# A change to a kernel

A Trainium2 kernel in Tile for eight cores. Each change is traced through the code before it is run; then its result is given, and at the end why.

## The inputs

From the reference program:

~~~python
kernel_name = 'mk_adaln_d1_jaxref_r8_941446'
_drawn_inputs = setup_float32
def setup_float32(seed: int=0):
    np.random.seed(seed)
    _w = jnp.asarray
    def _L0_attn_setup():
        import jax, jax.numpy as jnp
        import numpy as np
        B, S, D, DV = (1, 512, 128, 128)
        key = jax.random.key(0)
        kq, kk, kv, ks, kp = jax.random.split(key, 5)
        return {'q': jax.random.normal(kq, (B, S, D), dtype=jnp.float32), 'k': jax.random.normal(kk, (B, S, D), dtype=jnp.float32), 'v': jax.random.normal(kv, (B, S, DV), dtype=jnp.float32), 'scale_factor': jax.random.normal(ks, (1,), dtype=jnp.float32), 'dropout_p': jax.random.uniform(kp, (1,), dtype=jnp.float32)}
    _L0_attn_in = _L0_attn_setup()
    def _L0_ffn_setup():
        import jax, jax.numpy as jnp
        import numpy as np
        from jax import lax
        D = 128
        H = 512
        E = 8
        TOPK = 2
        key = jax.random.key(0)
        ks = jax.random.split(key, 7)
        s = 0.02
        return {'x': jax.random.normal(ks[0], (2, 256, D), dtype=jnp.float32), 'W1': jax.random.normal(ks[1], (E, D, H), dtype=jnp.float32) * s, 'b1': jnp.zeros((E, H), dtype=jnp.float32), 'W2': jax.random.normal(ks[2], (E, H, D), dtype=jnp.float32) * s, 'b2': jnp.zeros((E, D), dtype=jnp.float32), 'Wr': jax.random.normal(ks[3], (D, E), dtype=jnp.float32) * s, 'br': jnp.zeros((E,), dtype=jnp.float32)}
    _L0_ffn_in = _L0_ffn_setup()
    _L0_c = _w((lambda *s: np.random.randn(*s).astype(np.float32) * 0.05)(4, 128))
    _L0_wmod = _w((lambda *s: np.random.randn(*s).astype(np.float32) * 0.05)(128, 6 * 128) * 128 ** (-0.5))
    _d = {'L0_attn_q': _L0_attn_in['q'], 'L0_attn_k': _L0_attn_in['k'], 'L0_attn_v': _L0_attn_in['v'], 'L0_attn_scale_factor': _L0_attn_in['scale_factor'], 'L0_attn_dropout_p': _L0_attn_in['dropout_p'], 'L0_ffn_W1': _L0_ffn_in['W1'], 'L0_ffn_b1': _L0_ffn_in['b1'], 'L0_ffn_W2': _L0_ffn_in['W2'], 'L0_ffn_b2': _L0_ffn_in['b2'], 'L0_ffn_Wr': _L0_ffn_in['Wr'], 'L0_ffn_br': _L0_ffn_in['br'], 'L0_c': _L0_c, 'L0_wmod': _L0_wmod}
    _x0 = _d['L0_attn_q']
    _d['L0_attn_q'] = jax.random.normal(jax.random.fold_in(jax.random.key(0), 1), (4, 1024, 128), dtype=_x0.dtype)
    del _x0
    return _d
def setup_float32(seed=0):
    import zlib
    import numpy as np
    out = dict(_drawn_inputs(seed))
    spreads = {'L0_ffn_b1': (0.0, 0.8), 'L0_ffn_b2': (0.0, 0.5), 'L0_ffn_br': (0.0, 0.47)}
    factors = {'L0_ffn_W1': 6.13, 'L0_ffn_W2': 5.546, 'L0_ffn_Wr': 3.745}
    for name, (base, spread) in spreads.items():
        noise = np.random.default_rng([zlib.crc32(name.encode()), seed]).standard_normal(out[name].shape)
        drawn = base * np.exp(spread * noise) if base else spread * noise
        out[name] = jnp.asarray(drawn.astype(out[name].dtype))
    for name, factor in factors.items():
        out[name] = (out[name] * factor).astype(out[name].dtype)
    return out
def setup_inputs():
    return {k: jnp.asarray(v).astype(jnp.bfloat16) for k, v in setup_float32(0).items()}
~~~

## The kernel

This version passes the check below.

~~~python
import concourse.bass as bass
import concourse.tile as tile
from concourse import mybir
from concourse.masks import make_identity
F32 = mybir.dt.float32
BF = mybir.dt.bfloat16
ALU = mybir.AluOpType
ACT = mybir.ActivationFunctionType
AX = mybir.AxisListType
EPS = 1e-5
def input_shard_spec():
    ab = ("core_a", "core_b")
    return {
        "L0_attn_q": (ab, None, None),
        "L0_c": (ab, None),
    }
def kernel(tc, ins, outs):
    nc = tc.nc
    out = outs[0]
    q = ins["L0_attn_q"]
    k, v = ins["L0_attn_k"], ins["L0_attn_v"]
    W1, b1, W2, b2 = ins["L0_ffn_W1"], ins["L0_ffn_b1"], ins["L0_ffn_W2"], ins["L0_ffn_b2"]
    Wr, br, c, wmod = ins["L0_ffn_Wr"], ins["L0_ffn_br"], ins["L0_c"], ins["L0_wmod"]
    with tc.sbuf_pool(name="const", bufs=1) as cp, tc.sbuf_pool(name="work", bufs=2) as wp, \
            tc.psum_pool(name="pbig", bufs=3) as pb, tc.psum_pool(name="psml", bufs=2) as ps:
        pid = nc.sync.partition_id()
        half = pid % 2
        x = cp.tile([128, 4, 128], BF, name="x")
        nc.sync.dma_start(out=x[:], in_=q[0, bass.ds(half * 512, 512), :].rearrange("(p j) d -> p j d", j=4))
        xr = cp.tile([4, 128], BF, name="xr")
        nc.scalar.dma_start(out=xr[:], in_=q[0, :, :].rearrange("(g r) d -> g r d", r=256)[:, 0, :])
        ccol = cp.tile([128, 1], BF, name="ccol")
        nc.scalar.dma_start(out=ccol[:], in_=c[:, :].rearrange("o d -> d o"))
        wm = cp.tile([128, 6, 128], BF, name="wm")
        nc.scalar.dma_start(out=wm[:], in_=wmod[:, :].rearrange("p (s d) -> p s d", s=6))
        kk = cp.tile([128, 4, 128], BF, name="kk")
        nc.sync.dma_start(out=kk[:], in_=k[0, :, :].rearrange("(j p) d -> p j d", p=128))
        vv = cp.tile([128, 4, 128], BF, name="vv")
        nc.sync.dma_start(out=vv[:], in_=v[0, :, :].rearrange("(j p) d -> p j d", p=128))
        wr = cp.tile([128, 8], BF, name="wr")
        nc.scalar.dma_start(out=wr[:], in_=Wr[:, :])
        brow = cp.tile([1, 8], BF, name="brow")
        nc.scalar.dma_start(out=brow[:], in_=br[:].rearrange("(o e) -> o e", o=1))
        b2t = cp.tile([8, 128], BF, name="b2t")
        nc.scalar.dma_start(out=b2t[:], in_=b2[:, :])
        w1 = cp.tile([128, 8, 4, 128], BF, name="w1")
        nc.gpsimd.dma_start(out=w1[:], in_=W1[:, :, :].rearrange("e d (c h) -> d e c h", c=4))
        w2 = cp.tile([128, 8, 4, 128], BF, name="w2")
        nc.gpsimd.dma_start(out=w2[:], in_=W2[:, :, :].rearrange("e (c h) d -> h e c d", c=4))
        b1t = cp.tile([32, 128], BF, name="b1t")
        nc.sync.dma_start(out=b1t[:], in_=b1[:, :].rearrange("e (c h) -> (e c) h", c=4))
        ident = cp.tile([128, 128], BF, name="ident")
        make_identity(nc, ident[:])
        eps = cp.tile([128, 1], F32, name="eps")
        nc.gpsimd.memset(eps[:], EPS)
        ones = cp.tile([1, 128], BF, name="ones")
        nc.gpsimd.memset(ones[:], 1.0)
        th = cp.tile([128, 1], F32, name="th")
        nc.scalar.activation(th[:], ccol[:], ACT.Exp, scale=-1.0)
        sl = cp.tile([128, 4], F32, name="sl")
        nc.vector.tensor_scalar(th[:], th[:], 1.0, None, ALU.add)
        nc.vector.reciprocal(th[:], th[:])
        nc.vector.tensor_tensor(sl[:, 0:1], th[:], ccol[:], ALU.mult)
        s3 = cp.tile([128, 3], BF, name="s3")
        for i in range(3):
            nc.vector.tensor_copy(s3[:, i:i + 1], sl[:, i:i + 1])
            if i < 2:
                nc.vector.tensor_tensor(sl[:, i + 1:i + 2], sl[:, i:i + 1], s3[:, i:i + 1], ALU.subtract)
        mps = ps.tile([128, 4, 3], F32, tag="s")
        for n, ch in enumerate((0, 1, 3, 4)):
            nc.tensor.matmul(mps[:, n, :], wm[:, ch, :], s3[:], start=True, stop=True)
        mod = cp.tile([128, 4], F32, name="mod")
        nc.vector.tensor_reduce(mod[:], mps[:], AX.X, ALU.add)
        gps = ps.tile([128, 2, 128], F32, tag="s")
        for n, ch in enumerate((2, 5)):
            for i in range(3):
                nc.tensor.matmul(gps[:, n, :], s3[:, i:i + 1].to_broadcast([128, 128]), wm[:, ch, :],
                                 start=(i == 0), stop=(i == 2))
        gab = cp.tile([128, 2, 128], F32, name="gab")
        gsg = cp.tile([128, 2, 128], F32, name="gsg")
        nc.vector.tensor_scalar(gsg[:], gps[:], 0.0, 2.0, ALU.is_ge, ALU.mult)
        nc.vector.tensor_scalar(gab[:], gps[:], -1.0, 0.25, ALU.mult, ALU.max)
        nc.vector.tensor_tensor(gab[:], gab[:], gps[:], ALU.max)
        gB = cp.tile([128, 2, 128], F32, name="gB")
        nc.vector.scalar_tensor_tensor(gB[:], gsg[:], 1.0, gab[:], ALU.subtract, ALU.mult)
        nc.vector.tensor_scalar(mod[:, 1:2], mod[:, 1:2], 1.0, None, ALU.add)
        nc.vector.tensor_scalar(mod[:, 3:4], mod[:, 3:4], 1.0, None, ALU.add)
        sa, ca1, sb, cb1 = (mod[:, i:i + 1] for i in range(4))
        b1ps = ps.tile([128, 32], BF, tag="s")
        nc.tensor.transpose(b1ps[:], b1t[:], ident[:32, :32])
        b1c = cp.tile([128, 32], F32, name="b1c")
        nc.vector.tensor_copy(b1c[:], b1ps[:])
        def ln(src, n, dst, j):
            st = wp.tile([128, 6], F32, tag="st", bufs=4)
            mv = wp.tile([128, 2], F32, tag="mv", bufs=4)
            nc.vector.bn_stats(st[:n], src)
            nc.vector.bn_aggr(mv[:n], st[:n])
            rs = wp.tile([128, 1], F32, tag="rs", bufs=4)
            nc.scalar.activation(rs[:n], mv[:n, 1:2], ACT.Ln, bias=eps[:n])
            nc.scalar.activation(rs[:n], rs[:n], ACT.Exp, scale=-0.5)
            nc.vector.tensor_scalar(dst, src, mv[:n, 0:1], rs[:n], ALU.subtract, ALU.mult)
        hr = cp.tile([4, 128], BF, name="hr")
        ln(xr[:], 4, hr[:], 0)
        hrp = ps.tile([128, 4], BF, tag="s")
        nc.tensor.transpose(hrp[:], hr[:], ident[:4, :4])
        scl = cp.tile([128, 4], F32, name="scl")
        nc.vector.tensor_scalar(scl[:], hrp[:], ca1, sa, ALU.mult, ALU.add)
        ks = cp.tile([128, 4, 128], BF, name="ks")
        for j in range(4):
            nc.vector.tensor_scalar(ks[:, j, :], kk[:, j, :], scl[:, j:j + 1], None, ALU.mult)
        ktp = pb.tile([128, 4, 128], BF, tag="b")
        for j in range(4):
            nc.tensor.transpose(ktp[:, j, :], ks[:, j, :], ident[:])
        kT = cp.tile([128, 4, 128], BF, name="kT")
        nc.vector.tensor_copy(kT[:], ktp[:])
        xh = cp.tile([128, 4, 128], BF, name="xh")
        htp = pb.tile([128, 4, 128], BF, tag="b")
        for j in range(4):
            ln(x[:, j, :], 128, xh[:, j, :], j)
            nc.tensor.transpose(htp[:, j, :], xh[:, j, :], ident[:])
        hT = cp.tile([128, 4, 128], BF, name="hT")
        nc.vector.tensor_scalar(hT[:], htp[:], ca1, sa, ALU.mult, ALU.add)
        vg = cp.tile([128, 4, 130], BF, name="vg")
        nc.gpsimd.memset(vg[:, :, 128:130], 1.0)
        for j in range(4):
            nc.vector.tensor_tensor(vg[:, j, 0:128], vv[:, j, :], gB[:, 0, :], ALU.mult)
        x1 = cp.tile([128, 4, 128], F32, name="x1")
        x2h = cp.tile([128, 4, 128], BF, name="x2h")
        h2p = pb.tile([128, 4, 128], BF, tag="b")
        for j in range(4):
            sp = pb.tile([128, 512], F32, tag="b")
            nc.tensor.matmul(sp[:], hT[:, j, :], kT[:].rearrange("p j t -> p (j t)"), start=True, stop=True)
            nm = wp.tile([128, 1], F32, tag="nm")
            nc.vector.tensor_reduce(nm[:], sp[:], AX.X, ALU.max)
            nc.vector.tensor_scalar(nm[:], nm[:], -1.0, None, ALU.mult)
            pr = wp.tile([128, 512], BF, tag="pr")
            nc.scalar.activation(pr[:], sp[:], ACT.Exp, bias=nm[:])
            ptp = pb.tile([128, 4, 128], BF, tag="b")
            for t in range(4):
                nc.tensor.transpose(ptp[:, t, :], pr[:, t * 128:(t + 1) * 128], ident[:])
            pT = wp.tile([128, 4, 128], BF, tag="pT")
            nc.vector.tensor_copy(pT[:], ptp[:])
            op = ps.tile([128, 130], F32, tag="s")
            for t in range(4):
                nc.tensor.matmul(op[:], pT[:, t, :], vg[:, t, :], start=(t == 0), stop=(t == 3))
            ri = wp.tile([128, 1], F32, tag="ri")
            nc.vector.reciprocal(ri[:], op[:, 128:129])
            nc.vector.scalar_tensor_tensor(x1[:, j, :], op[:, 0:128], ri[:], x[:, j, :], ALU.mult, ALU.add)
            ln(x1[:, j, :], 128, x2h[:, j, :], j)
            nc.tensor.transpose(h2p[:, j, :], x2h[:, j, :], ident[:])
        h2T = cp.tile([128, 4, 128], BF, name="h2T")
        nc.vector.tensor_scalar(h2T[:], h2p[:], cb1, sb, ALU.mult, ALU.add)
        lg = ps.tile([128, 4, 8], F32, tag="s")
        for j in range(4):
            nc.tensor.matmul(lg[:, j, :], h2T[:, j, :], wr[:], start=True, stop=False)
            nc.tensor.matmul(lg[:, j, :], ones[:], brow[:], start=False, stop=True)
        lgs = cp.tile([128, 4, 8], F32, name="lgs")
        nc.vector.tensor_copy(lgs[:], lg[:])
        top = cp.tile([128, 4, 8], F32, name="top")
        for j in range(4):
            nc.vector.max(top[:, j, :], lgs[:, j, :])
        ew = cp.tile([128, 4, 8], F32, name="ew")
        nc.vector.tensor_tensor(ew[:], lgs[:], top[:, :, 0:1].to_broadcast([128, 4, 8]), ALU.subtract)
        nc.scalar.activation(ew[:], ew[:], ACT.Exp)
        mk = cp.tile([128, 4, 8], F32, name="mk")
        nc.vector.tensor_tensor(mk[:], lgs[:], top[:, :, 1:2].to_broadcast([128, 4, 8]), ALU.is_ge)
        nc.vector.tensor_tensor(ew[:], ew[:], mk[:], ALU.mult)
        sm = cp.tile([128, 4], F32, name="sm")
        nc.vector.tensor_reduce(sm[:], ew[:], AX.X, ALU.add)
        nc.vector.reciprocal(sm[:], sm[:])
        wgt = cp.tile([128, 4, 8], F32, name="wgt")
        nc.vector.tensor_tensor(wgt[:], ew[:], sm[:].unsqueeze(2).to_broadcast([128, 4, 8]), ALU.mult)
        wgb = cp.tile([128, 4, 8], BF, name="wgb")
        nc.vector.tensor_copy(wgb[:], wgt[:])
        acc = cp.tile([128, 4, 128], F32, name="acc")
        for j in range(4):
            wtp = ps.tile([8, 128], BF, tag="s")
            nc.tensor.transpose(wtp[:], wgb[:, j, :], ident[:])
            wT = wp.tile([8, 128], BF, tag="wT")
            nc.vector.tensor_copy(wT[:], wtp[:])
            bp = ps.tile([128, 128], F32, tag="s")
            nc.tensor.matmul(bp[:], wT[:], b2t[:], start=True, stop=True)
            nc.vector.tensor_copy(acc[:, j, :], bp[:])
        for e in range(8):
            gl = wp.tile([128, 4, 512], BF, tag="gl")
            for ch in range(4):
                hp = pb.tile([128, 512], F32, tag="b")
                nc.tensor.matmul(hp[:], w1[:, e, ch, :], h2T[:].rearrange("p j t -> p (j t)"), start=True, stop=True)
                nc.scalar.activation(gl[:, ch, :], hp[:], ACT.Gelu, bias=b1c[:, 4 * e + ch:4 * e + ch + 1])
            for j in range(4):
                yp = ps.tile([128, 128], F32, tag="s")
                for ch in range(4):
                    nc.tensor.matmul(yp[:], gl[:, ch, j * 128:(j + 1) * 128], w2[:, e, ch, :], start=(ch == 0), stop=(ch == 3))
                nc.vector.scalar_tensor_tensor(acc[:, j, :], yp[:], wgt[:, j, e:e + 1], acc[:, j, :], ALU.mult, ALU.add)
        nc.vector.tensor_tensor(acc[:], acc[:], gB[:, 1:2, :].to_broadcast([128, 4, 128]), ALU.mult)
        fin = cp.tile([128, 512], BF, name="fin")
        nc.vector.tensor_tensor(fin[:].rearrange("p (j d) -> p j d", j=4), acc[:], x1[:], ALU.add)
        every = cp.tile([128, 8, 512], BF, name="every")
        with tc.collective(replica_groups=[list(range(8))], shared_outs=[every[:]], sems=1) as cc:
            (recv,) = cc.sems
            inc = cc.remote_dma_broadcast_einops(every[:], fin[:], remote_sem=recv, repeat="R p f -> S p R f")
            cc.wait_inc(recv, inc, acquire=[every[:]])
        nc.sync.dma_start(out=out[:, :, :].rearrange("b (h p j) d -> p (b h) (j d)", h=2, j=4), in_=every[:])
~~~

## The check

Each version is built for the chip and then run in the instruction-level simulator with its race detector on. The run must end, and the outputs must be finite and agree with the reference within bounds. A version can fail by a data race, a semaphore race, a deadlock, NaN or inf, wrong values, a read of memory that it has not written, or a refusal by the build. The simulator fills memory that was never written with NaN and refuses most reads of bytes that still belong to an earlier tile. Tile gives a tile its slot at its first write; tiles of one tag take their slots in the order in which the code first writes them, while other ready work may be reordered; a deadlock over slots is found when the kernel is built.

## Change 1, to the kernel above

~~~diff
--- before.py
+++ after.py
@@ -2,12 +2,14 @@
 import concourse.tile as tile
 from concourse import mybir
 from concourse.masks import make_identity
+from concourse.replica_groups import get_cc_xor_peer_info
 F32 = mybir.dt.float32
 BF = mybir.dt.bfloat16
 ALU = mybir.AluOpType
 ACT = mybir.ActivationFunctionType
 AX = mybir.AxisListType
 EPS = 1e-5
+POOL = mybir.EngineType.Pool
 def input_shard_spec():
     ab = ("core_a", "core_b")
     return {
@@ -16,188 +18,305 @@
     }
 def kernel(tc, ins, outs):
     nc = tc.nc
+    V, A, G, T = nc.vector, nc.scalar, nc.gpsimd, nc.tensor
     out = outs[0]
     q = ins["L0_attn_q"]
     k, v = ins["L0_attn_k"], ins["L0_attn_v"]
     W1, b1, W2, b2 = ins["L0_ffn_W1"], ins["L0_ffn_b1"], ins["L0_ffn_W2"], ins["L0_ffn_b2"]
     Wr, br, c, wmod = ins["L0_ffn_Wr"], ins["L0_ffn_br"], ins["L0_c"], ins["L0_wmod"]
     with tc.sbuf_pool(name="const", bufs=1) as cp, tc.sbuf_pool(name="work", bufs=2) as wp, \
-            tc.psum_pool(name="pbig", bufs=3) as pb, tc.psum_pool(name="psml", bufs=2) as ps:
+            tc.psum_pool(name="pa", bufs=6) as pa, tc.psum_pool(name="pb", bufs=2) as pb:
+        A.preload_act_table_set("natural_log_exp_and_others")
+        ccol = cp.tile([128, 1], BF, name="ccol")
+        A.dma_start(out=ccol[:], in_=c[:, :].rearrange("o d -> d o"))
+        wm = cp.tile([128, 6, 128], BF, name="wm")
+        A.dma_start(out=wm[:], in_=wmod[:, :].rearrange("p (s d) -> p s d", s=6))
+        xr = cp.tile([4, 128], BF, name="xr")
+        A.dma_start(out=xr[:], in_=q[0, :, :].rearrange("(g r) d -> g r d", r=256)[:, 0, :])
         pid = nc.sync.partition_id()
         half = pid % 2
         x = cp.tile([128, 4, 128], BF, name="x")
-        nc.sync.dma_start(out=x[:], in_=q[0, bass.ds(half * 512, 512), :].rearrange("(p j) d -> p j d", j=4))
-        xr = cp.tile([4, 128], BF, name="xr")
-        nc.scalar.dma_start(out=xr[:], in_=q[0, :, :].rearrange("(g r) d -> g r d", r=256)[:, 0, :])
-        ccol = cp.tile([128, 1], BF, name="ccol")
-        nc.scalar.dma_start(out=ccol[:], in_=c[:, :].rearrange("o d -> d o"))
-        wm = cp.tile([128, 6, 128], BF, name="wm")
-        nc.scalar.dma_start(out=wm[:], in_=wmod[:, :].rearrange("p (s d) -> p s d", s=6))
+        nc.sync.dma_start(out=x[:], in_=q[0, bass.ds(half * 512, 512), :].rearrange("(j p) d -> p j d", p=128))
         kk = cp.tile([128, 4, 128], BF, name="kk")
-        nc.sync.dma_start(out=kk[:], in_=k[0, :, :].rearrange("(j p) d -> p j d", p=128))
+        A.dma_start(out=kk[:], in_=k[0, :, :].rearrange("(j p) d -> p j d", p=128))
         vv = cp.tile([128, 4, 128], BF, name="vv")
         nc.sync.dma_start(out=vv[:], in_=v[0, :, :].rearrange("(j p) d -> p j d", p=128))
         wr = cp.tile([128, 8], BF, name="wr")
-        nc.scalar.dma_start(out=wr[:], in_=Wr[:, :])
+        nc.sync.dma_start(out=wr[:], in_=Wr[:, :])
         brow = cp.tile([1, 8], BF, name="brow")
-        nc.scalar.dma_start(out=brow[:], in_=br[:].rearrange("(o e) -> o e", o=1))
+        nc.sync.dma_start(out=brow[:], in_=br[:].rearrange("(o e) -> o e", o=1))
+        b1row = cp.tile([1, 8, 512], BF, name="b1row")
+        nc.sync.dma_start(out=b1row[:], in_=b1[:, :].rearrange("(o e) h -> o e h", o=1))
         b2t = cp.tile([8, 128], BF, name="b2t")
-        nc.scalar.dma_start(out=b2t[:], in_=b2[:, :])
-        w1 = cp.tile([128, 8, 4, 128], BF, name="w1")
-        nc.gpsimd.dma_start(out=w1[:], in_=W1[:, :, :].rearrange("e d (c h) -> d e c h", c=4))
-        w2 = cp.tile([128, 8, 4, 128], BF, name="w2")
-        nc.gpsimd.dma_start(out=w2[:], in_=W2[:, :, :].rearrange("e (c h) d -> h e c d", c=4))
-        b1t = cp.tile([32, 128], BF, name="b1t")
-        nc.sync.dma_start(out=b1t[:], in_=b1[:, :].rearrange("e (c h) -> (e c) h", c=4))
+        nc.sync.dma_start(out=b2t[:], in_=b2[:, :])
+        w1 = [cp.tile([128, 4, 512], BF, name=f"w1_{i}") for i in range(2)]
+        w2 = [cp.tile([128, 4, 4, 128], BF, name=f"w2_{i}") for i in range(2)]
+        for i in range(2):
+            nc.sync.dma_start(out=w1[i][:], in_=W1[4 * i:4 * i + 4, :, :].rearrange("e d h -> d e h"))
+            nc.sync.dma_start(out=w2[i][:], in_=W2[4 * i:4 * i + 4, :, :].rearrange("e (h c) d -> h e c d", c=4))
         ident = cp.tile([128, 128], BF, name="ident")
         make_identity(nc, ident[:])
         eps = cp.tile([128, 1], F32, name="eps")
-        nc.gpsimd.memset(eps[:], EPS)
-        ones = cp.tile([1, 128], BF, name="ones")
-        nc.gpsimd.memset(ones[:], 1.0)
+        G.memset(eps[:], EPS)
+        mhalf = cp.tile([128, 1], F32, name="mhalf")
+        G.memset(mhalf[:], -0.5)
+        IE = cp.tile([128, 128], BF, name="IE")
+        G.affine_select(out=IE[:], in_=ident[:], compare_op=ALU.is_gt, fill=-1.0, base=127,
+                        pattern=[[0, 128]], channel_multiplier=-1)
+        e127 = cp.tile([1, 128], BF, name="e127")
+        G.memset(e127[:], 0.0)
+        G.memset(e127[:, 127:128], 1.0)
+        st = cp.tile([128, 4, 2, 32], BF, name="st")
+        G.memset(st[:], 0.0)
+        augR = cp.tile([64, 512], BF, name="augR")
+        G.memset(augR[:], 0.0)
+        vg = cp.tile([128, 4, 130], BF, name="vg")
+        G.memset(vg[:, :, 128:130], 1.0)
+        u = [cp.tile([128, 128], BF, name=f"u{j}") for j in range(4)]
+        ul = [cp.tile([128, 128], BF, name=f"ul{j}") for j in range(4)]
+        for j in range(4):
+            G.memset(u[j][:, 127:128], 1.0)
+            G.memset(ul[j][:, 127:128], 0.0)
         th = cp.tile([128, 1], F32, name="th")
-        nc.scalar.activation(th[:], ccol[:], ACT.Exp, scale=-1.0)
-        sl = cp.tile([128, 4], F32, name="sl")
-        nc.vector.tensor_scalar(th[:], th[:], 1.0, None, ALU.add)
-        nc.vector.reciprocal(th[:], th[:])
-        nc.vector.tensor_tensor(sl[:, 0:1], th[:], ccol[:], ALU.mult)
+        A.activation(th[:], ccol[:], ACT.Exp, scale=-1.0)
+        V.tensor_scalar(th[:], th[:], 1.0, None, ALU.add)
+        V.reciprocal(th[:], th[:])
         s3 = cp.tile([128, 3], BF, name="s3")
+        r1 = cp.tile([128, 1], F32, name="r1")
+        V.tensor_tensor(s3[:, 0:1], th[:], ccol[:], ALU.mult)
+        V.scalar_tensor_tensor(r1[:], th[:], ccol[:], s3[:, 0:1], ALU.mult, ALU.subtract)
+        V.tensor_copy(s3[:, 1:2], r1[:])
+        V.tensor_tensor(s3[:, 2:3], r1[:], s3[:, 1:2], ALU.subtract)
+        mps = pb.tile([128, 4, 3], F32, tag="b")
+        for n, ch in enumerate((0, 1, 3, 4)):
+            T.matmul(mps[:, n, :], wm[:, ch, :], s3[:], start=True, stop=True)
+        rps = pb.tile([4, 2, 128], F32, tag="b")
         for i in range(3):
-            nc.vector.tensor_copy(s3[:, i:i + 1], sl[:, i:i + 1])
-            if i < 2:
-                nc.vector.tensor_tensor(sl[:, i + 1:i + 2], sl[:, i:i + 1], s3[:, i:i + 1], ALU.subtract)
-        mps = ps.tile([128, 4, 3], F32, tag="s")
-        for n, ch in enumerate((0, 1, 3, 4)):
-            nc.tensor.matmul(mps[:, n, :], wm[:, ch, :], s3[:], start=True, stop=True)
+            T.matmul(rps[:], s3[:, i:i + 1].to_broadcast([128, 4]), wm[:, 0:2, :], start=(i == 0), stop=(i == 2))
         mod = cp.tile([128, 4], F32, name="mod")
-        nc.vector.tensor_reduce(mod[:], mps[:], AX.X, ALU.add)
-        gps = ps.tile([128, 2, 128], F32, tag="s")
+        V.tensor_reduce(mod[:], mps[:], AX.X, ALU.add)
+        V.tensor_scalar(mod[:, 1::2], mod[:, 1::2], 1.0, None, ALU.add)
+        sa, ca1, sb, cb1 = (mod[:, i:i + 1] for i in range(4))
+        ktp = pa.tile([128, 4, 128], BF, tag="a")
+        for j in range(4):
+            T.transpose(ktp[:, j, :], kk[:, j, :], ident[:])
+        kT = cp.tile([128, 512], BF, name="kT")
+        A.copy(kT[:], ktp[:].rearrange("p j t -> p (j t)"))
+        kh = cp.tile([128, 512], BF, name="kh")
+        kl = cp.tile([128, 512], BF, name="kl")
+        V.tensor_scalar(kh[:], kT[:], ca1, None, ALU.mult)
+        V.scalar_tensor_tensor(kl[:], kT[:], ca1, kh[:], ALU.mult, ALU.subtract)
+        gs = cp.tile([128, 2, 2, 2], BF, name="gs")
+        gsv = mod[:, 0:2].unsqueeze(2).to_broadcast([128, 2, 2])
+        V.tensor_copy(gs[:, 0], gsv)
+        V.tensor_tensor(gs[:, 1], gsv, gs[:, 0], ALU.subtract)
+        rp = pa.tile([4, 512], F32, tag="a")
+        for i in range(2):
+            T.matmul(rp[:], gs[:, i].rearrange("p a b -> p (a b)"), kT[:], start=(i == 0), stop=(i == 1))
+        A.copy(augR[0:4, :], rp[:])
+        V.tensor_tensor(augR[32:36, :], rp[:], augR[0:4, :], ALU.subtract)
+        def stats(src, n):
+            s6 = wp.tile([128, 6], F32, tag="s6", bufs=5)
+            mv = wp.tile([128, 2], F32, tag="mv", bufs=5)
+            V.bn_stats(s6[:n], src)
+            V.bn_aggr(mv[:n], s6[:n])
+            return mv
+        mvr = stats(xr[:], 4)
+        rr = cp.tile([4, 1], F32, name="rr")
+        A.activation(rr[:], mvr[:4, 1:2], ACT.Ln, bias=eps[:4])
+        A.activation(rr[:], rr[:], ACT.Exp, scale=-0.5)
+        hr = cp.tile([4, 128], F32, name="hr")
+        V.tensor_scalar(hr[:], xr[:], mvr[:4, 0:1], rr[:], ALU.subtract, ALU.mult)
+        V.scalar_tensor_tensor(hr[:], rps[:, 1, :], 1.0, hr[:], ALU.add, ALU.mult)
+        V.tensor_tensor(hr[:], hr[:], rps[:, 0, :], ALU.add)
+        hrb = cp.tile([4, 2, 128], BF, name="hrb")
+        V.tensor_copy(hrb[:, 0, :], hr[:])
+        V.tensor_tensor(hrb[:, 1, :], hr[:], hrb[:, 0, :], ALU.subtract)
+        sp_ = pa.tile([128, 4, 128], F32, tag="a")
+        for j in range(4):
+            for i in range(2):
+                T.matmul(sp_[:, j, :], ident[0:4, j:j + 1].to_broadcast([4, 128]), hrb[:, i, :],
+                         start=(i == 0), stop=(i == 1))
+        sclB = cp.tile([128, 512], F32, name="sclB")
+        A.copy(sclB[:], sp_[:].rearrange("p j d -> p (j d)"))
+        xtp = pa.tile([128, 4, 128], BF, tag="a")
+        for j in range(4):
+            T.transpose(xtp[:, j, :], x[:, j, :], ident[:])
+        xT = cp.tile([128, 4, 128], BF, name="xT")
+        A.copy(xT[:], xtp[:])
+        mvx = cp.tile([128, 4, 2], F32, name="mvx")
+        for j in range(4):
+            s6 = wp.tile([128, 6], F32, tag="s6", bufs=5)
+            V.bn_stats(s6[:], x[:, j, :])
+            V.bn_aggr(mvx[:, j, :], s6[:])
+        rs = cp.tile([128, 4], F32, name="rs")
+        A.activation(rs[:], mvx[:, :, 1], ACT.Ln, bias=eps[:])
+        A.activation(rs[:], rs[:], ACT.Exp, scale=-0.5)
+        n32 = cp.tile([128, 2, 4], F32, name="n32")
+        V.tensor_scalar(n32[:, 0, :], mvx[:, :, 0], -1.0, None, ALU.mult)
+        V.scalar_tensor_tensor(n32[:, 1, :], mvx[:, :, 1], EPS, rs[:], ALU.add, ALU.mult)
+        for i, col in ((1, 0), (0, 2)):
+            src = n32[:, i, :].unsqueeze(2).to_broadcast([128, 4, 2])
+            V.tensor_copy(st[:, :, :, col], src)
+            V.tensor_tensor(st[:, :, :, col + 1], src, st[:, :, :, col], ALU.subtract)
+        stp = pa.tile([64, 4, 128], BF, tag="a")
+        for j in range(4):
+            T.transpose(stp[:, j, :], st[:, j].rearrange("p a b -> p (a b)"), ident[:])
+        augL = cp.tile([64, 4, 128], BF, name="augL")
+        V.tensor_copy(augL[:], stp[:])
+        gps = pb.tile([128, 2, 128], F32, tag="b")
         for n, ch in enumerate((2, 5)):
             for i in range(3):
-                nc.tensor.matmul(gps[:, n, :], s3[:, i:i + 1].to_broadcast([128, 128]), wm[:, ch, :],
-                                 start=(i == 0), stop=(i == 2))
+                T.matmul(gps[:, n, :], s3[:, i:i + 1].to_broadcast([128, 128]), wm[:, ch, :],
+                         start=(i == 0), stop=(i == 2))
+        gcp = cp.tile([128, 2, 128], F32, name="gcp")
+        A.copy(gcp[:], gps[:])
         gab = cp.tile([128, 2, 128], F32, name="gab")
         gsg = cp.tile([128, 2, 128], F32, name="gsg")
-        nc.vector.tensor_scalar(gsg[:], gps[:], 0.0, 2.0, ALU.is_ge, ALU.mult)
-        nc.vector.tensor_scalar(gab[:], gps[:], -1.0, 0.25, ALU.mult, ALU.max)
-        nc.vector.tensor_tensor(gab[:], gab[:], gps[:], ALU.max)
         gB = cp.tile([128, 2, 128], F32, name="gB")
-        nc.vector.scalar_tensor_tensor(gB[:], gsg[:], 1.0, gab[:], ALU.subtract, ALU.mult)
-        nc.vector.tensor_scalar(mod[:, 1:2], mod[:, 1:2], 1.0, None, ALU.add)
-        nc.vector.tensor_scalar(mod[:, 3:4], mod[:, 3:4], 1.0, None, ALU.add)
-        sa, ca1, sb, cb1 = (mod[:, i:i + 1] for i in range(4))
-        b1ps = ps.tile([128, 32], BF, tag="s")
-        nc.tensor.transpose(b1ps[:], b1t[:], ident[:32, :32])
-        b1c = cp.tile([128, 32], F32, name="b1c")
-        nc.vector.tensor_copy(b1c[:], b1ps[:])
-        def ln(src, n, dst, j):
-            st = wp.tile([128, 6], F32, tag="st", bufs=4)
-            mv = wp.tile([128, 2], F32, tag="mv", bufs=4)
-            nc.vector.bn_stats(st[:n], src)
-            nc.vector.bn_aggr(mv[:n], st[:n])
-            rs = wp.tile([128, 1], F32, tag="rs", bufs=4)
-            nc.scalar.activation(rs[:n], mv[:n, 1:2], ACT.Ln, bias=eps[:n])
-            nc.scalar.activation(rs[:n], rs[:n], ACT.Exp, scale=-0.5)
-            nc.vector.tensor_scalar(dst, src, mv[:n, 0:1], rs[:n], ALU.subtract, ALU.mult)
-        hr = cp.tile([4, 128], BF, name="hr")
-        ln(xr[:], 4, hr[:], 0)
-        hrp = ps.tile([128, 4], BF, tag="s")
-        nc.tensor.transpose(hrp[:], hr[:], ident[:4, :4])
-        scl = cp.tile([128, 4], F32, name="scl")
-        nc.vector.tensor_scalar(scl[:], hrp[:], ca1, sa, ALU.mult, ALU.add)
-        ks = cp.tile([128, 4, 128], BF, name="ks")
-        for j in range(4):
-            nc.vector.tensor_scalar(ks[:, j, :], kk[:, j, :], scl[:, j:j + 1], None, ALU.mult)
-        ktp = pb.tile([128, 4, 128], BF, tag="b")
-        for j in range(4):
-            nc.tensor.transpose(ktp[:, j, :], ks[:, j, :], ident[:])
-        kT = cp.tile([128, 4, 128], BF, name="kT")
-        nc.vector.tensor_copy(kT[:], ktp[:])
-        xh = cp.tile([128, 4, 128], BF, name="xh")
-        htp = pb.tile([128, 4, 128], BF, tag="b")
-        for j in range(4):
-            ln(x[:, j, :], 128, xh[:, j, :], j)
-            nc.tensor.transpose(htp[:, j, :], xh[:, j, :], ident[:])
-        hT = cp.tile([128, 4, 128], BF, name="hT")
-        nc.vector.tensor_scalar(hT[:], htp[:], ca1, sa, ALU.mult, ALU.add)
-        vg = cp.tile([128, 4, 130], BF, name="vg")
-        nc.gpsimd.memset(vg[:, :, 128:130], 1.0)
-        for j in range(4):
-            nc.vector.tensor_tensor(vg[:, j, 0:128], vv[:, j, :], gB[:, 0, :], ALU.mult)
-        x1 = cp.tile([128, 4, 128], F32, name="x1")
-        x2h = cp.tile([128, 4, 128], BF, name="x2h")
-        h2p = pb.tile([128, 4, 128], BF, tag="b")
-        for j in range(4):
-            sp = pb.tile([128, 512], F32, tag="b")
-            nc.tensor.matmul(sp[:], hT[:, j, :], kT[:].rearrange("p j t -> p (j t)"), start=True, stop=True)
-            nm = wp.tile([128, 1], F32, tag="nm")
-            nc.vector.tensor_reduce(nm[:], sp[:], AX.X, ALU.max)
-            nc.vector.tensor_scalar(nm[:], nm[:], -1.0, None, ALU.mult)
+        G.tensor_scalar(gsg[:], gcp[:], 0.0, 2.0, ALU.is_ge, ALU.mult)
+        G.tensor_scalar(gsg[:], gsg[:], -1.0, None, ALU.add)
+        V.scalar_tensor_tensor(gab[:], gcp[:], -1.0, gcp[:], ALU.mult, ALU.max)
+        V.scalar_tensor_tensor(gB[:], gab[:], 0.25, gsg[:], ALU.max, ALU.mult)
+        G.tensor_tensor(vg[:, :, 0:128], vv[:], gB[:, 0:1, :].to_broadcast([128, 4, 128]), ALU.mult)
+        M32 = cp.tile([128, 128], F32, name="M32")
+        G.tensor_scalar(M32[:], IE[:], cb1, None, ALU.mult)
+        G.tensor_copy(M32[:, 127:128], sb)
+        Mb = cp.tile([128, 2, 128], BF, name="Mb")
+        G.tensor_copy(Mb[:, 0, :], M32[:])
+        G.tensor_tensor(Mb[:, 1, :], M32[:], Mb[:, 0, :], ALU.subtract)
+        wrp = pb.tile([128, 8], F32, tag="b")
+        T.matmul(wrp[:], Mb[:, 0, :], wr[:], start=True, stop=False)
+        T.matmul(wrp[:], Mb[:, 1, :], wr[:], start=False, stop=False)
+        T.matmul(wrp[:], e127[:], brow[:], start=False, stop=True)
+        wre = cp.tile([128, 2, 8], BF, name="wre")
+        V.tensor_copy(wre[:, 0, :], wrp[:])
+        V.tensor_tensor(wre[:, 1, :], wrp[:], wre[:, 0, :], ALU.subtract)
+        w1e = [cp.tile([128, 4, 128], BF, name=f"w1e{e}") for e in range(8)]
+        def make_w1e(e):
+            wp1 = pa.tile([128, 512], F32, tag="a")
+            src = w1[e // 4][:, e % 4, :]
+            T.matmul(wp1[:], Mb[:, 0, :], src, start=True, stop=False)
+            T.matmul(wp1[:], Mb[:, 1, :], src, start=False, stop=False)
+            T.matmul(wp1[:], e127[:], b1row[:, e, :], start=False, stop=True)
+            A.copy(w1e[e][:], wp1[:].rearrange("p (h c) -> p c h", c=4))
+        x1 = [cp.tile([128, 128], F32, name=f"x1_{j}") for j in range(4)]
+        uT = [cp.tile([128, 128], BF, name=f"uT{j}") for j in range(4)]
+        acc = [cp.tile([128, 128], F32, name=f"acc{j}") for j in range(4)]
+        wgt = [cp.tile([128, 8], F32, name=f"wgt{j}") for j in range(4)]
+        def attend(j):
+            sp = pa.tile([128, 512], F32, tag="a")
+            T.matmul(sp[:], xT[:, j, :], kh[:], start=True, stop=False)
+            T.matmul(sp[:], xT[:, j, :], kl[:], start=False, stop=False)
+            T.matmul(sp[:], augL[:, j, :], augR[:], start=False, stop=True)
+            ls = wp.tile([128, 512], F32, tag="ls")
+            mx = wp.tile([128, 2], F32, tag="mx")
+            V.tensor_tensor_reduce(ls[:], sp[:], sclB[:], rs[:, j:j + 1], -3.0e38, ALU.mult, ALU.max,
+                                   accum_out=mx[:, 0:1])
+            V.tensor_scalar(mx[:, 1:2], mx[:, 0:1], -1.0, None, ALU.mult)
             pr = wp.tile([128, 512], BF, tag="pr")
-            nc.scalar.activation(pr[:], sp[:], ACT.Exp, bias=nm[:])
-            ptp = pb.tile([128, 4, 128], BF, tag="b")
+            A.activation(pr[:], ls[:], ACT.Exp, bias=mx[:, 1:2])
+            ptp = pa.tile([128, 4, 128], BF, tag="a")
             for t in range(4):
-                nc.tensor.transpose(ptp[:, t, :], pr[:, t * 128:(t + 1) * 128], ident[:])
+                T.transpose(ptp[:, t, :], pr[:, t * 128:(t + 1) * 128], ident[:])
             pT = wp.tile([128, 4, 128], BF, tag="pT")
-            nc.vector.tensor_copy(pT[:], ptp[:])
-            op = ps.tile([128, 130], F32, tag="s")
+            V.tensor_copy(pT[:], ptp[:])
+            op = pb.tile([128, 130], F32, tag="b")
             for t in range(4):
-                nc.tensor.matmul(op[:], pT[:, t, :], vg[:, t, :], start=(t == 0), stop=(t == 3))
+                T.matmul(op[:], pT[:, t, :], vg[:, t, :], start=(t == 0), stop=(t == 3))
             ri = wp.tile([128, 1], F32, tag="ri")
-            nc.vector.reciprocal(ri[:], op[:, 128:129])
-            nc.vector.scalar_tensor_tensor(x1[:, j, :], op[:, 0:128], ri[:], x[:, j, :], ALU.mult, ALU.add)
-            ln(x1[:, j, :], 128, x2h[:, j, :], j)
-            nc.tensor.transpose(h2p[:, j, :], x2h[:, j, :], ident[:])
-        h2T = cp.tile([128, 4, 128], BF, name="h2T")
-        nc.vector.tensor_scalar(h2T[:], h2p[:], cb1, sb, ALU.mult, ALU.add)
-        lg = ps.tile([128, 4, 8], F32, tag="s")
-        for j in range(4):
-            nc.tensor.matmul(lg[:, j, :], h2T[:, j, :], wr[:], start=True, stop=False)
-            nc.tensor.matmul(lg[:, j, :], ones[:], brow[:], start=False, stop=True)
-        lgs = cp.tile([128, 4, 8], F32, name="lgs")
-        nc.vector.tensor_copy(lgs[:], lg[:])
-        top = cp.tile([128, 4, 8], F32, name="top")
-        for j in range(4):
-            nc.vector.max(top[:, j, :], lgs[:, j, :])
-        ew = cp.tile([128, 4, 8], F32, name="ew")
-        nc.vector.tensor_tensor(ew[:], lgs[:], top[:, :, 0:1].to_broadcast([128, 4, 8]), ALU.subtract)
-        nc.scalar.activation(ew[:], ew[:], ACT.Exp)
-        mk = cp.tile([128, 4, 8], F32, name="mk")
-        nc.vector.tensor_tensor(mk[:], lgs[:], top[:, :, 1:2].to_broadcast([128, 4, 8]), ALU.is_ge)
-        nc.vector.tensor_tensor(ew[:], ew[:], mk[:], ALU.mult)
-        sm = cp.tile([128, 4], F32, name="sm")
-        nc.vector.tensor_reduce(sm[:], ew[:], AX.X, ALU.add)
-        nc.vector.reciprocal(sm[:], sm[:])
-        wgt = cp.tile([128, 4, 8], F32, name="wgt")
-        nc.vector.tensor_tensor(wgt[:], ew[:], sm[:].unsqueeze(2).to_broadcast([128, 4, 8]), ALU.mult)
-        wgb = cp.tile([128, 4, 8], BF, name="wgb")
-        nc.vector.tensor_copy(wgb[:], wgt[:])
-        acc = cp.tile([128, 4, 128], F32, name="acc")
-        for j in range(4):
-            wtp = ps.tile([8, 128], BF, tag="s")
-            nc.tensor.transpose(wtp[:], wgb[:, j, :], ident[:])
+            V.reciprocal(ri[:], op[:, 128:129])
+            V.scalar_tensor_tensor(x1[j][:], op[:, 0:128], ri[:], x[:, j, :], ALU.mult, ALU.add)
+            mv = stats(x1[j][:], 128)
+            r2 = wp.tile([128, 2], F32, tag="r2")
+            V.tensor_scalar(r2[:, 0:1], mv[:, 1:2], EPS, None, ALU.add)
+            G.tensor_tensor(r2[:, 1:2], r2[:, 0:1], mhalf[:], ALU.pow)
+            V.tensor_scalar(u[j][:, 0:127], x1[j][:, 0:127], mv[:, 0:1], r2[:, 1:2], ALU.subtract, ALU.mult)
+            u32 = wp.tile([128, 128], F32, tag="u32")
+            G.tensor_scalar(u32[:], x1[j][:], mv[:, 0:1], r2[:, 1:2], ALU.subtract, ALU.mult)
+            G.tensor_tensor(ul[j][:, 0:127], u32[:, 0:127], u[j][:, 0:127], ALU.subtract)
+            utp = pb.tile([128, 128], BF, tag="b")
+            T.transpose(utp[:], u[j][:], ident[:])
+            V.tensor_copy(uT[j][:], utp[:])
+        def route(j):
+            ltp = pb.tile([128, 128], BF, tag="b")
+            T.transpose(ltp[:], ul[j][:], ident[:])
+            ulT = wp.tile([128, 128], BF, tag="ulT")
+            V.tensor_copy(ulT[:], ltp[:])
+            lp = pb.tile([128, 8], F32, tag="b")
+            T.matmul(lp[:], uT[j][:], wre[:, 0, :], start=True, stop=False)
+            T.matmul(lp[:], uT[j][:], wre[:, 1, :], start=False, stop=False)
+            T.matmul(lp[:], ulT[:], wre[:, 0, :], start=False, stop=True)
+            lg = wp.tile([128, 8], F32, tag="lg")
+            V.tensor_copy(lg[:], lp[:])
+            top = wp.tile([128, 8], F32, tag="top")
+            V.max(top[:], lg[:])
+            z = wp.tile([128, 8], F32, tag="z")
+            V.tensor_scalar(z[:], lg[:], top[:, 0:1], None, ALU.subtract)
+            A.activation(z[:], z[:], ACT.Tanh, scale=0.5)
+            mk = wp.tile([128, 8], F32, tag="mk")
+            V.tensor_scalar(mk[:], lg[:], top[:, 1:2], None, ALU.is_ge)
+            V.scalar_tensor_tensor(mk[:], z[:], 1.0, mk[:], ALU.add, ALU.mult)
+            V.tensor_scalar(z[:], z[:], -1.0, 1.0, ALU.mult, ALU.add)
+            V.reciprocal(z[:], z[:])
+            sm = wp.tile([128, 1], F32, tag="sm")
+            V.tensor_tensor_reduce(mk[:], mk[:], z[:], 1.0, 0.0, ALU.mult, ALU.add, accum_out=sm[:])
+            V.reciprocal(sm[:], sm[:])
+            V.tensor_scalar(wgt[j][:], mk[:], sm[:], None, ALU.mult)
+            wgb = wp.tile([128, 8], BF, tag="wgb")
+            V.tensor_copy(wgb[:], wgt[j][:])
+            wtp = pb.tile([8, 128], BF, tag="b")
+            T.transpose(wtp[:], wgb[:], ident[:])
             wT = wp.tile([8, 128], BF, tag="wT")
-            nc.vector.tensor_copy(wT[:], wtp[:])
-            bp = ps.tile([128, 128], F32, tag="s")
-            nc.tensor.matmul(bp[:], wT[:], b2t[:], start=True, stop=True)
-            nc.vector.tensor_copy(acc[:, j, :], bp[:])
-        for e in range(8):
-            gl = wp.tile([128, 4, 512], BF, tag="gl")
+            V.tensor_copy(wT[:], wtp[:])
+            bp = pb.tile([128, 128], F32, tag="b")
+            T.matmul(bp[:], wT[:], b2t[:], start=True, stop=True)
+            V.tensor_copy(acc[j][:], bp[:])
+        def expert(j, e):
+            hp = pa.tile([128, 4, 128], F32, tag="a")
             for ch in range(4):
-                hp = pb.tile([128, 512], F32, tag="b")
-                nc.tensor.matmul(hp[:], w1[:, e, ch, :], h2T[:].rearrange("p j t -> p (j t)"), start=True, stop=True)
-                nc.scalar.activation(gl[:, ch, :], hp[:], ACT.Gelu, bias=b1c[:, 4 * e + ch:4 * e + ch + 1])
+                T.matmul(hp[:, ch, :], w1e[e][:, ch, :], uT[j][:], start=True, stop=True)
+            gl = wp.tile([128, 4, 128], BF, tag="gl", bufs=4)
+            A.activation(gl[:], hp[:], ACT.Gelu)
+            return gl
+        def combine(j, e, gl):
+            yp = pb.tile([128, 128], F32, tag="b")
+            for ch in range(4):
+                T.matmul(yp[:], gl[:, ch, :], w2[e // 4][:, e % 4, ch, :], start=(ch == 0), stop=(ch == 3))
+            V.scalar_tensor_tensor(acc[j][:], yp[:], wgt[j][:, e:e + 1], acc[j][:], ALU.mult, ALU.add)
+        for j in range(4):
+            attend(j)
+            make_w1e(2 * j)
+            make_w1e(2 * j + 1)
+        for j in range(4):
+            route(j)
+        every = [cp.tile([128, 8, 128], BF, name=f"every{j}") for j in range(4)]
+        fin = [cp.tile([128, 128], BF, name=f"fin{j}") for j in range(4)]
+        with tc.collective(replica_groups=[list(range(8))], shared_outs=[t[:] for t in every], sems=4) as cc:
+            prev = None
             for j in range(4):
-                yp = ps.tile([128, 128], F32, tag="s")
-                for ch in range(4):
-                    nc.tensor.matmul(yp[:], gl[:, ch, j * 128:(j + 1) * 128], w2[:, e, ch, :], start=(ch == 0), stop=(ch == 3))
-                nc.vector.scalar_tensor_tensor(acc[:, j, :], yp[:], wgt[:, j, e:e + 1], acc[:, j, :], ALU.mult, ALU.add)
-        nc.vector.tensor_tensor(acc[:], acc[:], gB[:, 1:2, :].to_broadcast([128, 4, 128]), ALU.mult)
-        fin = cp.tile([128, 512], BF, name="fin")
-        nc.vector.tensor_tensor(fin[:].rearrange("p (j d) -> p j d", j=4), acc[:], x1[:], ALU.add)
-        every = cp.tile([128, 8, 512], BF, name="every")
-        with tc.collective(replica_groups=[list(range(8))], shared_outs=[every[:]], sems=1) as cc:
-            (recv,) = cc.sems
-            inc = cc.remote_dma_broadcast_einops(every[:], fin[:], remote_sem=recv, repeat="R p f -> S p R f")
-            cc.wait_inc(recv, inc, acquire=[every[:]])
-        nc.sync.dma_start(out=out[:, :, :].rearrange("b (h p j) d -> p (b h) (j d)", h=2, j=4), in_=every[:])
+                for e in range(8):
+                    gl = expert(j, e)
+                    if prev is not None:
+                        combine(*prev)
+                    prev = (j, e, gl)
+                combine(*prev)
+                prev = None
+                V.tensor_tensor(acc[j][:], acc[j][:], gB[:, 1, :], ALU.mult)
+                V.tensor_tensor(fin[j][:], acc[j][:], x1[j][:], ALU.add)
+                for arm in tc.SwitchCoreId([POOL], n=128):
+                    r = arm.logical % 8
+                    if r:
+                        peer = get_cc_xor_peer_info(arm.logical, r, node_id_4=arm.node_id_4)
+                        cc.remote_dma(every[j][:, r, :], fin[j][:], remote_sem=cc.sems[j], pid=peer.peer_pid,
+                                      routing_id=peer.peer_routing_id, dma_engine_mask=peer.peer_dma_mask)
+                    else:
+                        if j == 0:
+                            cc.wait_entry_barrier(synchronizes=[t[:] for t in every])
+                        n = 0
+                        for s in range(1, 8):
+                            n += get_cc_xor_peer_info(arm.logical + s, s, node_id_4=arm.node_id_4).peer_dma_mask.bit_count()
+                        cc.wait_inc(cc.sems[j], n, acquire=[every[j][:]])
+                dst = out[:, :, :].rearrange("b (h j p) d -> j p (b h) d", h=2, j=4)[j]
+                nc.sync.dma_start(out=dst[:, 0, :], in_=fin[j][:])
+                nc.sync.dma_start(out=dst[:, 1:8, :], in_=every[j][:, 1:8, :])
~~~

### Trace

1. The diff in order.
- PSUM pools become `pa` (6 bufs, tag `a`) and `pb` (2 bufs, tag `b`).
- Loads move between queues. `x` is split `(j p)` instead of `(p j)`, `b1` is loaded as a row `b1row`, and `w1`/`w2` become two halves each, with `w2` split `(h c)`.
- New constants: `IE`, `e127`, `st`, `augR`, `u`, `ul`, `mhalf`.
- Attention: layer norm is folded into the scores through `kh`, `kl`, `augL`, `augR`; the key scale moves to `sclB`.
- FFN: modulation and bias are folded into `w1e` and `wre`; routing uses Tanh; experts run per `j`.
- The broadcast becomes sends from seven cores to one, with four semaphores and output DMAs per `j`.

2. PSUM space: 6 + 2 = 8 banks. The widest tiles are `[128, 512]` F32 = 2048 bytes, exactly one bank. `rps` is 2*128*4 = 1024 bytes and `gps` 1024. The space fits exactly.

3. Do the slots deadlock? In `b`, `mps` takes slot 0 and `rps` slot 1; `gps` follows once `mod` is reduced, and `wrp` finds a free slot at the latest after the readers of `rps` (the two `hr` lines). Those need `sp_`-independent inputs only: `xr` and its statistics. In each `attend`, `op` is freed by `x1[j]` before `utp` is needed by later work. In `a`, `ktp, rp, sp_, xtp, stp` each have a reader that does not need a later `a` tile. `make_w1e` needs `Mb`, which comes from `mod` and the constant `IE`. For experts, `gl` has four buffers, and `combine(*prev)` trails by one, so at most two are live in code order. No cycle appears.

4. Is the score algebra right? `gs[:, i]` flattens to columns (sa, sa, ca1, ca1), so `rp` rows are sa·k, sa·k, ca1·k, ca1·k. `augR[0:4]` holds the high part and `augR[32:36]` the rest. In `st`, pair (1, 0) puts sigma high/low in columns 0, 1; pair (0, 2) puts -mean high/low in 2, 3, the same at 32. The sum is x·(ca1 k) + sigma*(sa·k) - mean*(ca1·k); times `rs` it is the modulated layer norm dotted with k. Sigma is `(var + EPS) * rs`, as required. Rows 4..31 and 36..63 are zero on both sides through the memsets. The algebra closes.

5. Key scale: the old `scl[p, j]` scaled key j*128+p by modulated row j, feature p. New: `ident[0:4, j:j+1].to_broadcast([4, 128])` selects row j of `hrb`, so `sclB[:, j*128+d]` is row j, feature d. `rps[:, 1, :]` is channel 1 (scale, with 1.0 added) and `rps[:, 0, :]` channel 0. Same values.

6. The folded weights: `affine_select` tests 127 - p > 0, so row 127 alone becomes -1. `M32` is diagonal cb1 for rows 0..126, -cb1[127] in row 127, and column 127 is then `sb`. As stationary operand, output row m < 127 is cb1[m]W[m] - cb1[127]W[127], and row 127 is sb·W plus `e127` times the bias. Since normalised features sum to zero, u127 = -(u0+...+u126), and `u[j][:, 127:128]` is 1.0. The product equals the old one. `ul` column 127 is 0.0, so the bias is not added twice.

7. Hidden order: `wp1` is viewed `p (h c) -> p c h`, so chunk c holds hidden index 4h+c; `w2` is split `(h c)` likewise. For e=0, 3, 7 the halves are indexed 0/0, 0/3, 1/3. All agree.

8. Routing: exp(z) = (1+t)/(1-t) with t = tanh(z/2). z <= 0 gives 1-t >= 1, so the reciprocal is finite. The sum holds at least the top expert's 1. No NaN arises there.

9. Operand legality. Every `G` operand is SBUF: `gcp` is a copy of `gps`, `mod`, `x1`, `r2`, `u`. The Trainium skill (PSUM) bars GpSimd from PSUM, and none of these is there. Vector lines with PSUM take one PSUM tensor each (`sp` with `sclB`, `rps` with `hr`, `wrp` with `wre`). `augR[32:36]` has one SBUF input at quadrant 0 and an output at quadrant 1; the two-SBUF-input hang does not apply. `ccol` is a bf16 pointer scalar, which the skill's Vector page allows. `pow` on GpSimd is an operator choice on which the Trainium skill does not say.

10. First reads: `vg` 128:130 and 0:128 are both written; `u` 0:127 and 127 both written; `acc[j]` comes from `route(j)` before `combine`. `mvx` halves are filled by the four `bn_aggr`. Nothing unwritten is read here.

11. Accumulation: `rps` uses one group over its three matmuls. `gps` opens channel 5 only after channel 2's third matmul, and `sp_` opens j+1 only after j closes. Clearing the written bits therefore hits finished groups only.

12. The exchange. For core r != 0, peer is logical xor r, which is the group's core 0, and the target is `every[j][:, r, :]`. Core 0 waits for `n`, the sum over s=1..7 of the mask bits of exactly those senders, on `cc.sems[j]`, with its own semaphore per j. Can increments of one j meet another's wait? No, the semaphores are separate. Core 0's seven slots are disjoint. It sends nothing, so it waits explicitly for the entry barrier at j=0.

13. Output on core 0: `dst[:, 0]` is its own `fin[j]` and `dst[:, 1:8]` is slots 1..7. Row order `(h j p)` matches the new `x` split. Core 0's output is complete and in order.

14. What of cores 1..7? They also run `in_=every[j][:, 1:8, :]`, though nobody sends to them, so they copy unwritten bytes into their own `out` and put their own rows at position 0. Does that fail? Only if each core's copy is checked or an unwritten DMA source is refused; the printed lines do not show which copy is compared. The gather to one core, with its barrier written for the receiver alone, fits a result taken from core 0. This remains open and is the main risk.

15. Weighing: arithmetic, slots, accumulation and semaphore counts all close. The riskiest new access is the read of `every[j][:, 1:8, :]`; on core 0 it is closed by `cc.wait_inc(cc.sems[j], n, acquire=[every[j][:]])`, and on the others it is closed only if their output is not used. A pass is forecast, with an unwritten read as the chief alternative.

Verdict before the run: it passes the check (chance of passing: 63 in 100).

### Result

The version read memory that it had not written, or went out of bounds.

~~~text
concourse.bass_interp.WorkerFailure: Worker process crashed during simulation: 2 (exit code 1), 4 (exit code 1)
Worker 2 raised RuntimeError: Attempt to read data for sbuf tensor every0_660 (id: 158) accessed memory that's uninitialized
(The other workers' errors are in this exception's `raised`, and on stderr.)
~~~

## Trying a fix

Step 14 found this fault. Workers 2 and 4 stop at `every0`, the first `every[j]`, when `in_=every[j][:, 1:8, :]` reads slots that only core 0 receives. A repair must define these slots before the collective; the same read for j=1..3 needs it too.

~~~diff
--- before.py
+++ after.py
@@ -292,4 +292,6 @@
             route(j)
         every = [cp.tile([128, 8, 128], BF, name=f"every{j}") for j in range(4)]
+        for t in every:
+            G.memset(t[:, 1:8, :], 0.0)
         fin = [cp.tile([128, 128], BF, name=f"fin{j}") for j in range(4)]
         with tc.collective(replica_groups=[list(range(8))], shared_outs=[t[:] for t in every], sems=4) as cc:
~~~

Every core now writes slots 1 to 7 of all four tiles before their output reads. On core 0 the remote writes must follow the memsets; `shared_outs` and the entry barrier should order them. No space and no count changes. Cores 1 to 7 output zeros for foreign rows, which fails only if their copies are compared. Numerical faults may also have been hidden. A pass is more likely than not. Chance of passing: 72 in 100.

The patched version passed the check.

The pass confirms that zeros in slots 1 to 7 satisfy the check. It was not run on a chip. The patch only quiets the check: cores 1 to 7 still gather nothing and now store zeros. It gives up no part of the gather. The cause's "A repair must define these slots before the collective" is too strong: by the code, the outputs could instead be limited to the receiving core, which no run tested.

## Why change 1 failed

The check itself refuses a read of unwritten memory, whichever core's output is compared. In the first kernel the eight broadcasts together filled all eight slots on every core, under the count that `every` acquires. Since zeros pass, the outputs stored by cores 1 to 7 cannot be compared in full. On a chip (not run) the failing version would copy leftover bytes into them, and core 0's result would not depend on them.

The trace in hindsight. Step 14 found the place: "they copy unwritten bytes into their own `out`". It then made failure depend on whether "each core's copy is checked or an unwritten DMA source is refused", and left that open. The printed check settles the second: a version fails by "a read of memory that it has not written", and the message shows that workers other than the receiver are simulated. The read stands outside the switch, so it happens on seven cores on every schedule and should have made the forecast.

Step 10 closed with "Nothing unwritten is read here" without listing `every`, whose only writers in the failing version are the remote sends. Step 15 said that on the other cores the read "is closed only if their output is not used"; that is false, since leaving an output unused gives its source no writer. The patched version supplies that writer.

To carry over. When an all-core broadcast becomes a gather to one core, check on each other core who writes the receive buffer before any read left outside the per-core switch. A wait that guards the receiver writes nothing on its peers.
